# A change to a kernel

A Trainium2 kernel in raw Bass. Each change is traced through the code before it is run; then its result is given, and at the end why.

## The inputs

From the reference program:

~~~python
kernel_name = 'mk_seq_preln_d2_jaxref_r8_1d0784'
~~~

The reference program's inputs, by name, type and shape:

~~~text
L0_attn_x: float32 [2, 1024, 128]
L0_attn_Wq: float32 [128, 128]
L0_attn_Wk: float32 [128, 128]
L0_attn_Wv: float32 [128, 128]
L0_attn_Wo: float32 [128, 128]
L0_attn_W_gamma: float32 [16]
L0_attn_b_gamma: float32 [16]
L0_attn_W_lambda: float32 [16]
L0_attn_b_lambda: float32 [16]
L0_ffn_router_w: float32 [16, 128]
L0_ffn_bias: float32 [16]
L0_ffn_gate_w: float32 [16, 128, 128]
L0_ffn_up_w: float32 [16, 128, 128]
L0_ffn_down_w: float32 [16, 128, 128]
L0_ffn_sh_gate_w: float32 [128, 256]
L0_ffn_sh_up_w: float32 [128, 256]
L0_ffn_sh_down_w: float32 [256, 128]
L1_attn_A: float32 [128, 128]
L1_attn_B: float32 [128, 128]
L1_attn_C: float32 [128, 128]
L1_attn_gamma: float32 [128]
L1_attn_beta: float32 [128]
L1_ffn_q_w: float32 [128, 128]
L1_ffn_q_b: float32 [128]
L1_ffn_k_w: float32 [128, 64]
L1_ffn_k_b: float32 [64]
L1_ffn_v_w: float32 [128, 64]
L1_ffn_v_b: float32 [64]
L1_ffn_o_w: float32 [128, 128]
L1_ffn_o_b: float32 [128]
L1_ffn_router_w: float32 [128, 8]
L1_ffn_router_b: float32 [8]
L1_ffn_w1: float32 [8, 128, 256]
L1_ffn_b1: float32 [8, 256]
L1_ffn_w2: float32 [8, 256, 128]
L1_ffn_b2: float32 [8, 128]
~~~

## The kernel

This version passes the check below. Parts that the changes do not touch are left out, as marked.

~~~python
from contextlib import ExitStack
import concourse.bass as bass
from concourse import mybir
F32 = mybir.dt.float32
I32 = mybir.dt.int32
F16 = mybir.dt.float16
BF16 = mybir.dt.bfloat16
ALU = mybir.AluOpType
ACT = mybir.ActivationFunctionType
AX = mybir.AxisListType.X
B, T, D = 2, 1024, 128
P = 128
NT = B * T // P
TB = T // P
CH = 512
# ... lines 16 to 22 stand in the diff
HG = 4
NHG = H3 // HG
LN_EPS = 1e-5
ZSCALE = 64.0
RSQRT_SEED = float(0x5F3759DF)
class Chain:
    def __init__(self, eng, sem, base=0):
        self.eng, self.sem, self.base, self.n = eng, sem, base, 0
    def __call__(self, ins):
        self.n += 1
        ins.then_inc(self.sem, 1)
        self.eng.wait_ge(self.sem, self.base + self.n)
        return ins
# ... lines 36 to 40 left out
        link(nc.vector.scalar_tensor_tensor(out=t, in0=x, scalar=-0.5, in1=t, op0=ALU.mult, op1=ALU.mult))
        link(nc.vector.scalar_tensor_tensor(out=y, in0=t, scalar=1.5, in1=y, op0=ALU.add, op1=ALU.mult))
def ln_moments(nc, link, stats, small):
    mean, rstd, dif, cv = (small[:, k, :] for k in range(4))
    nc.vector.tensor_tensor(dif, stats[:, :, 1], stats[:, :, 4], ALU.subtract)
    nc.vector.tensor_tensor(mean, stats[:, :, 1], stats[:, :, 4], ALU.add)
    link(nc.vector.tensor_tensor(cv, stats[:, :, 2], stats[:, :, 5], ALU.add))
    nc.vector.tensor_scalar(mean, mean, 0.5, None, ALU.mult)
    nc.vector.tensor_scalar(cv, cv, 1.0 / D, LN_EPS, ALU.mult, ALU.add)
    link(nc.vector.tensor_tensor(dif, dif, dif, ALU.mult))
    link(nc.vector.scalar_tensor_tensor(out=cv, in0=dif, scalar=0.25, in1=cv, op0=ALU.mult, op1=ALU.add))
    rsqrt(nc, link, rstd, cv, dif)
def layer_norm(nc, link, dst, src, stats, small, done, n=NT):
    for i in range(n):
        ins = nc.vector.bn_stats(stats[:, i, :], src[:, i, :])
    link(ins)
    ln_moments(nc, link, stats, small)
# ... lines 58 to 63 stand in the diff
        def sb(name, shape, dt=F32):
            return ctx.enter_context(nc.sbuf_tensor(name, shape, dt))
        def sem(name):
            return ctx.enter_context(nc.semaphore(name))
        banks = ctx.enter_context(nc.psum_tensor("banks", [P, 8, 512], F32))
        ps = [banks[:, i, :] for i in range(8)]
        m = {
            "x": sb("x", [P, NT, D]), "xn": sb("xn", [P, NT, D]), "xT": sb("xT", [P, B * T]),
            "stats": sb("stats", [P, NT, 6]), "small": sb("small", [P, 4, NT]),
            "ident": sb("ident", [P, P]), "banks": banks,
        }
# ... lines 75 to 86 stand in the diff
        stored = sem("stored")
        with nc.Block() as block:
            @block.sync
            def _(sp):
                o = out.rearrange("b (i p) d -> p (b i) d", p=P)
                for c in range(NC):
                    sp.dma_start(o[:, 4 * c:4 * c + 4, :], m["x"][:, 4 * c:4 * c + 4, :]).then_inc(stored, 16)
                sp.wait_ge(stored, 16 * NC)
def scoped(nc, own):
    def sb(name, shape, dt=F32):
        return own.enter_context(nc.sbuf_tensor(name, shape, dt))
    def sem(name):
        return own.enter_context(nc.semaphore(name))
    return sb, sem
def gated_recurrence(nc, own, a, m, g, ps):
    sb, sem = scoped(nc, own)
    x, xn, xT, stats, small, ident = (m[k] for k in ("x", "xn", "xT", "stats", "small", "ident"))
# ... lines 104 to 106 left out
    par = sb("par", [P, 4, H1])
# ... lines 108 to 117 left out
    S = sb("S", [P, 2, T])
    qS = sb("qS", [P, 2, T])
    ld_w, ld_p, ld_o = sem("a_ld_w"), sem("a_ld_p"), sem("a_ld_o")
    dve, xn_done, xT_ps, xT_done = sem("a_dve"), sem("a_xn"), sem("a_xT_ps"), sem("a_xT")
    rep, proj, proj_out, kt_ps, ksq_done, s_done = (sem("a_" + n) for n in
                                                     ("rep", "proj", "proj_out", "kt", "ksq", "s"))
    z_done, th_done, gate_done, exp_ps, rho_out, u_done = (sem("a_" + n) for n in
                                                          ("z", "th", "gate", "exp", "rho", "u"))
    rho_spread, g_spread = sem("a_rho_spread"), sem("a_g_spread")
    k_ps, w_done, S_done, qS_done, o_ps = (sem("a_" + n) for n in ("kps", "w", "S", "qS", "o"))
    def spread(gate):
        return gate.rearrange("p i (h o) -> p (i h) o", o=1).broadcast_to([P, NT * H1, DK])
    with nc.Block() as block:
        @block.sync
        def _(sp):
            xin = a["x"].rearrange("b (i p) d -> p (b i) d", p=P)
            for c in range(NC):
                sp.dma_start(x[:, 4 * c:4 * c + 4, :], xin[:, 4 * c:4 * c + 4, :]).then_inc(g["ld_x"][c], 16)
# ... lines 136 to 182 left out
        def _(pe):
# ... lines 184 to 200 left out
            for c in range(NC):
# ... lines 202 to 207 left out
                for k in range(2):
                    for i in range(4):
                        mm = nc.tensor.transpose(ps[2 * (c % 2) + k][:, P * i:P * i + P],
# ... lines 211 to 217 left out
            def key_column(n):
                if n >= 2:
                    pe.wait_ge(w_done, n - 1)
                for h in range(2):
                    c = T * (n // DK) + CH * h
                    mm = nc.tensor.matmul(ps[2 * (n % 2) + h][:], wk_rep[:, n % DK, :], xT[:, c:c + CH],
# ... lines 224 to 226 left out
            for n in range(B * DK):
# ... lines 228 to 231 left out
                for i in range(TB):
                    mm = nc.tensor.matmul(ps[4 + 2 * b + i // 4][:, P * (i % 4):P * (i % 4) + P],
# ... lines 234 to 237 left out
        def _(ve):
# ... lines 239 to 258 left out
            for k in range(2):
                link(nc.vector.tensor_tensor(gat[:, k], s1[:], bc(2 * k), ALU.mult))
                ins = nc.vector.tensor_tensor(gat[:, k], gat[:, k], bc(2 * k + 1), ALU.add)
                if k == 0:
                    link(ins)
            ins.then_inc(z_done, 1)
            ve.wait_ge(th_done, 1)
# ... lines 266 to 272 left out
            for c in range(NC):
                ve.wait_ge(exp_ps, 2 * c + 2)
                cols = slice(CH * c, CH * c + CH)
                nc.vector.tensor_tensor(uT[:, cols], vT[:, cols], ps[2 * (c % 2) + 1][:], ALU.mult).then_inc(u_done, 1)
            ve.wait_ge(u_done, NC)
            ve.wait_ge(rho_out, NC)
            for n in range(B * DK):
                b = n // DK
                ve.wait_ge(k_ps, n + 1)
                for h in range(2):
                    ins = nc.vector.tensor_tensor(w[:, n % 2, CH * h:CH * h + CH],
                                                  uT[:, T * b + CH * h:T * b + CH * h + CH],
                                                  ps[2 * (n % 2) + h][:], ALU.mult)
                ins.then_inc(w_done, 1)
# ... lines 287 to 289 left out
                nc.vector.tensor_tensor_scan(S[:, n % 2, :], rhoE[:, T * b:T * b + T], w[:, n % 2, :], 0.0,
                                             ALU.mult, ALU.add).then_inc(S_done, 1)
            for b in range(B):
                ve.wait_ge(o_ps, DK * (b + 1))
                for h in range(2):
                    i = TB * b + 4 * h
                    xs = x[:, i:i + 4, :].rearrange("p i d -> p (i d)")
                    nc.vector.tensor_tensor(xs, xs, ps[4 + 2 * b + h][:], ALU.add)
def turn_tiles(nc, eng, ps, src, ident, ready, turned, first=0):
    for i in range(first, first + NT):
        eng.wait_ge(ready, i + 1)
        nc.tensor.transpose(ps[i // 4][:, P * (i % 4):P * (i % 4) + P], src[:, i, :], ident[:]).then_inc(turned, 1)
# ... lines 302 to 308 stand in the diff
    low_g = sb("b_low_g", [P, NG, NG])
    sc = sb("b_sc", [P, NT, E0])
    s = sb("b_s", [P, NT, E0])
    gs = sb("b_gs", [P, 6, NT, NG])
# ... lines 313 to 327 stand in the diff
            sp.dma_start(rw[:], a["router0"]).then_inc(ld_c, 16)
            sp.dma_start(bias[:], a["bias0"].rearrange("(o e) -> o e", o=1).broadcast_to([P, E0])).then_inc(ld_c, 16)
            sp.dma_start(low_e[:].rearrange("p i j -> p (i j)"),
# ... lines 331 to 344 stand in the diff
                act.wait_ge(xT_ps, 4 * c + 4)
                nc.scalar.copy(xT[:, CH * c:CH * c + CH], ps[c][:]).then_inc(xT_done, 1)
            act.wait_ge(logit, 1)
# ... lines 348 to 358 stand in the diff
            pe.wait_ge(ld_c, 64)
            pe.wait_ge(xT_done, NC)
            for i in range(NT):
# ... lines 362 to 393 stand in the diff
            nc.vector.memset(tot[:], 0.0).then_inc(hu_done, 2)
            nc.vector.memset(rk[:], 0.0).then_inc(acc_done, 2)
            layer_norm(nc, link, xn, x, stats, small, xn_done)
            ve.wait_ge(esig, 1)
            flat = lambda t: t.rearrange("p i e -> p (i e)")
            link(nc.vector.tensor_scalar(flat(sc[:]), flat(sc[:]), 1.0, None, ALU.add))
            link(nc.vector.reciprocal(flat(sc[:]), flat(sc[:])))
            link(nc.vector.tensor_tensor(s[:], sc[:], bias[:].rearrange("p (o e) -> p o e", o=1).broadcast_to([P, NT, E0]),
# ... lines 402 to 415 left out
            link(nc.vector.tensor_tensor(s_g, s_g, keep_e, ALU.mult))
            link(nc.vector.tensor_scalar(flat(keep), flat(keep), 1.0, None, ALU.subtract))
            link(nc.vector.tensor_tensor(s_g, s_g, keep_e, ALU.add))
            ranks(nc, link, rk[:], s[:], rank, low_e, E0)
            link(nc.vector.tensor_scalar(flat(rk[:]), flat(rk[:]), float(K0), None, ALU.is_lt))
            link(nc.vector.tensor_tensor(sc[:], sc[:], rk[:], ALU.mult))
            link(nc.vector.tensor_reduce(tot[:], sc[:], AX, ALU.add))
# ... lines 423 to 454 stand in the diff
    other = val.rearrange("p t (o j) -> p t o j", o=1).broadcast_to([P, NT, n, n])
    own = val.rearrange("p t (i o) -> p t i o", o=1).broadcast_to([P, NT, n, n])
    lower = low[:].rearrange("p (o i) j -> p o (i j)", o=1).broadcast_to([P, NT, n * n])
    nc.vector.tensor_tensor(gt, other, own, ALU.is_gt)
    link(nc.vector.tensor_tensor(eq, other, own, ALU.is_equal))
    link(nc.vector.tensor_tensor(scratch[:, 1, :, 0:n * n], scratch[:, 1, :, 0:n * n], lower, ALU.mult))
    link(nc.vector.tensor_tensor(gt, gt, eq, ALU.add))
    link(nc.vector.tensor_reduce(out, gt, AX, ALU.add))
# ... lines 463 to 470 stand in the diff
    gb = sb("c_gb", [P, 2, D])
    h1 = sb("c_h1", [P, RING, B], F16)
# ... lines 473 to 557 stand in the diff
            link(ins)
            ln_moments(nc, link, stats, small)
            for i in range(NT):
                ins = nc.vector.tensor_scalar(xn[:, i, :], ps[i // 4][:, P * (i % 4):P * (i % 4) + P],
                                              small[:, 0, i:i + 1], small[:, 1, i:i + 1], ALU.subtract, ALU.mult)
            link(ins)
            whole = lambda k: gb[:, k, :].rearrange("p (o e) -> p o e", o=1).broadcast_to([P, NT, D])
# ... lines 565 to 567 left out
def attention_experts(nc, own, a, m, g, ps):
    sb, sem = scoped(nc, own)
# ... lines 570 to 576 left out
GROUPS = B * NHG
UNITS = HG * TB
AHEAD = 4
PIECES = 4
PIECE = T // PIECES
TURN_AT = 6
MAX_AT = UNITS - 2
READ = 2 * PIECES
# ... lines 585 to 593 left out
def attention(nc, own, a, m, g, ps, mla):
    sb, sem = scoped(nc, own)
    x, xn, xT, stats, small, ident = (m[k] for k in ("x", "xn", "xT", "stats", "small", "ident"))
# ... lines 597 to 621 left out
    ld_c, dve, xn_done, xT_ps, xT_done = (sem("d_" + n) for n in ("ldc", "dve", "xn", "xT_ps", "xT"))
    qk_ps, qk_done, split, v_ps, v_done, hs_in = (sem("d_" + n) for n in ("qk_ps", "qk", "split", "v_ps", "v", "hs"))
    r_ps, r_out, km_done, qh_done, vs_done = (sem("d_" + n) for n in ("r_ps", "r_out", "km", "qh", "vs"))
    s_ps, s_max, m_done, qm_ps, qm_out = (sem("d_" + n) for n in ("s_ps", "smax", "m", "qm_ps", "qm_out"))
    e_ps, e_done, pv, ot_done, ot_ps, ao_done = (sem("d_" + n) for n in ("e_ps", "e", "pv", "ot", "ot_ps", "ao"))
# ... lines 627 to 640 left out
    with nc.Block() as block:
# ... lines 642 to 701 left out
        def _(pool):
# ... lines 703 to 705 left out
            nc.gpsimd.tensor_tensor(x[:], x[:], xn[:], ALU.add).then_inc(hs_in, 1)
            def one_head_rows(dst, side, n, done):
                for hh in range(HG):
                    src = rows[:, side, bass.ds(n, 1), :].rearrange("p o t -> p (o t)")
                    nc.gpsimd.tensor_tensor(dst[:, hh, :], src, col[:, 3 + hh:4 + hh].broadcast_to([P, T]), ALU.mult).then_inc(done, 1)
# ... lines 711 to 713 left out
            pool.wait_ge(ld_c, LOADS)
# ... lines 715 to 718 left out
            pool.wait_ge(v_done, B)
            pool.wait_ge(vs_done, 1)
            values_of(0, 0)
            def group(n, k, more):
                if more:
                    pool.wait_ge(s_ps, n * (2 * UNITS) + 2 * UNITS)
                    one_head_rows(qh[:, k], 0, n + 2, qh_done)
                pool.wait_ge(e_ps, n * UNITS + 1)
                one_head_rows(km[:, 1 - k], 1, n + 1, km_done)
                pool.wait_ge(pv, n * (TB * PIECES) + (READ + 1))
# ... lines 729 to 735 left out
        def _(pe):
            turn_tiles(nc, pe, ps, xn, ident, xn_done, xT_ps)
            pe.wait_ge(ld_c, LOADS)
            for c in range(NC):
                pe.wait_ge(xT_done, c + 1)
                nc.tensor.matmul(ps[4 + c][:], wqk[:], xT[:, CH * c:CH * c + CH], start=True, stop=True).then_inc(qk_ps, 1)
# ... lines 742 to 745 left out
            def spread(i):
                n, side, h = SPREADS[i]
                c = (n // NHG) * T + CH * h
                if i >= 6:
                    pe.wait_ge(r_out, i - 5)
                for k in range(PARTS):
                    if i < 4:
                        pe.wait_ge(split, PARTS * (c // CH) + k + 1)
# ... lines 754 to 774 stand in the diff
                for h in range(2):
                    nc.tensor.matmul(ps[h][:], idb[:], rows[:, 0, bass.ds(n, 1), CH * h:CH * h + CH].rearrange("p o t -> p (o t)"),
                                     start=True, stop=False, skip_group_check=True)
                    for i in range(4):
                        st = 4 * h + i
                        mm = nc.tensor.matmul(ps[h][:, P * i:P * i + P], mrow[:, st].rearrange("p h c -> p (h c)"), idb[:],
                                              start=False, stop=True, skip_group_check=True)
                    mm.then_inc(qm_ps, 1)
            def weights(n, k, u):
                tt, hh = u // HG, u % HG
                if not isinstance(n, int) or n or u >= 2:
                    pe.wait_ge(e_done, n * UNITS + (u - 1))
                for h in range(2):
                    mm = nc.tensor.matmul(ps[2 + 2 * (u % 2) + h][:], km[:, k, hh, P * tt:P * tt + P],
                                          qm[:, k, CH * h:CH * h + CH], start=True, stop=True)
                mm.then_inc(e_ps, 1)
            def values(n, k, v):
                tt, piece = v // PIECES, v % PIECES
                if piece == 0:
                    pe.wait_ge(e_done, n * UNITS + HG * (tt + 1))
                c = PIECE * piece
                for hh in range(HG):
                    mm = nc.tensor.matmul(ps[6 + c // CH][32 * hh:32 * hh + 32, c % CH:c % CH + PIECE], vs[:, k, tt, hh, :],
# ... lines 798 to 800 left out
                mm.then_inc(pv, 1)
            def turn_outputs(n, seen):
                pe.wait_ge(ot_done, n * 2 + 2)
                pe.wait_ge(s_max, seen)
                for i in range(TB):
                    mm = nc.tensor.transpose(ps[i // 4][:, P * (i % 4):P * (i % 4) + P], ot[:, P * i:P * i + P], ident[:])
                mm.then_inc(ot_ps, 1)
            def group(n, k, before, after):
                seen = lambda u: n * (2 * UNITS) + (2 * UNITS + 2 * (u + AHEAD))
                for u in range(UNITS):
# ... lines 811 to 817 stand in the diff
                        pe.wait_ge(vs_done, n + 2)
                    if u >= PIECES:
# ... lines 820 to 832 stand in the diff
                spread(i)
            pe.wait_ge(qh_done, HG)
            pe.wait_ge(v_done, B)
            done = 4
            for u in range(UNITS):
                scores(0, 0, u)
                while done < len(SPREADS) and done < 4 + (u + 1):
# ... lines 840 to 850 left out
            pe.wait_ge(ao_done, GROUPS - 1)
            turn_outputs(GROUPS - 1, GROUPS * 2 * UNITS)
            pe.wait_ge(ao_done, GROUPS)
            for i in range(NT):
                nc.tensor.transpose(ps[i // 4][0:LAT, P * (i % 4):P * (i % 4) + P], ao[:, i, :], ident[:]).then_inc(aoT_ps, 1)
            for c in range(NC):
                pe.wait_ge(aoT_done, c + 1)
                nc.tensor.matmul(ps[4 + c][:], wo[:], aoT[:, CH * c:CH * c + CH], start=True, stop=True).then_inc(mla_ps, 1)
        @block.vector
        def _(ve):
# ... lines 861 to 863 left out
            for c in range(NC):
# ... lines 865 to 871 left out
                if c == 0:
                    ve.wait_ge(ld_c, LOADS)
                    for b in range(B):
                        ve.wait_ge(v_ps, NT)
                        nc.vector.tensor_tensor(vall[:, NHG * b:NHG * b + NHG].rearrange("p g s h k -> p s g (h k)"),
                                                ps[b][:].rearrange("p (s g e) -> p s g e", s=TB, g=NHG),
                                                vb[:].rearrange("p (o g e) -> p o g e", o=1, g=NHG).broadcast_to([P, TB, NHG, HG * KPH]),
                                                ALU.add).then_inc(v_done, 1)
# ... lines 880 to 931 left out
    sb, sem = scoped(nc, own)
    x, ident = m["x"], m["ident"]
    wt = sb("e_wt", [P, 2, 4, D])
# ... lines 935 to 943 left out
    tot = sb("e_tot", [P, NT])
    combT = sb("e_combT", [E1, B * T])
    act_ = sb("e_act", [P, 2, 2, CH])
    ld_c, ld_w = sem("e_ld_c"), [sem("e_ld_w0"), sem("e_ld_w1")]
    b_cur = sem("e_b_cur")
    dve, logit, arg, ex_done, comb_done = (sem("e_" + n) for n in ("dve", "logit", "arg", "ex", "comb"))
    cT_ps, cT_done, b_ps, h_ps, act_done, y_ps, acc_done = (sem("e_" + n) for n in
                                                           ("cT_ps", "cT", "b_ps", "h", "act", "y", "acc"))
# ... lines 952 to 1006 left out
            def up(k, e, c):
                if k or c >= 2:
                    pe.wait_ge(act_done, e * (2 * NC) + 2 * (c - 1))
                for h in range(2):
                    nc.tensor.matmul(ps[2 * (c % 2) + h][:], wt[:, k, h, :], mla[:, CH * c:CH * c + CH],
                                     start=True, stop=True).then_inc(h_ps, 1)
            def down(k, e, c):
                pe.wait_ge(act_done, e * (2 * NC) + (2 * c + 2))
                pe.wait_ge(acc_done, e * NC + (c + 1))
                for i in range(4):
                    for h in range(2):
                        mm = nc.tensor.matmul(ps[4 + c % 2][:, P * i:P * i + P], act_[:, c % 2, h, P * i:P * i + P],
                                              wt[:, k, 2 + h, :], start=(h == 0), stop=(h == 1))
                mm.then_inc(y_ps, 1)
# ... lines 1021 to 1110 left out
~~~

## The check

Each version is built for the chip and then run in the instruction-level simulator with its race detector on. The run must end, and the outputs must be finite and agree with the reference within bounds. A version can fail by a data race, a semaphore race, a deadlock, NaN or inf, wrong values, a read of memory that it has not written, or a refusal by the build. The simulator fills memory that was never written with NaN and refuses most reads of bytes that still belong to an earlier tile.

## Change 1, to the kernel above

~~~diff
--- before.py
+++ after.py
@@ -16,7 +16,9 @@
 NC = B * T // CH
 H1, DK = 16, 8
 E0, NG, TKG, K0, NSH = 16, 4, 2, 4, 2
-W0 = E0 + NSH
+WR = 4
+SEG = 256
+SEGS = T // SEG
 H3, KPH = 16, 4
 LAT = H3 * KPH
 E1, TOPK = 8, 2
@@ -58,6 +60,9 @@
     for i in range(n):
         nc.vector.tensor_scalar(dst[:, i, :], src[:, i, :], small[:, 0, i:i + 1], small[:, 1, i:i + 1],
                                 ALU.subtract, ALU.mult).then_inc(done, 1)
+def seg_tiles(c):
+    n = SEG // P
+    return [b * TB + c * n + q for b in range(B) for q in range(n)]
 def build(nc, a, out, stage):
     ctx = ExitStack()
     with ctx:
@@ -75,12 +80,15 @@
         g = {"ld_x": [sem(f"ld_x{i}") for i in range(NC)], "ld_id": sem("ld_id")}
         with ExitStack() as own:
             gated_recurrence(nc, own, a, m, g, ps)
-        if stage >= 2:
-            with ExitStack() as own:
-                grouped_experts(nc, own, a, m, g, ps)
-        if stage >= 3:
-            with ExitStack() as own:
-                gelu_recurrence(nc, own, a, m, g, ps)
+        with ExitStack() as both:
+            m["wt"] = both.enter_context(nc.sbuf_tensor("wt", [P, WR, 3, D], F32))
+            m["comb"] = both.enter_context(nc.sbuf_tensor("comb", [P, NT, E0], F32))
+            if stage >= 2:
+                with ExitStack() as own:
+                    grouped_experts(nc, own, a, m, g, ps)
+            if stage >= 3:
+                with ExitStack() as own:
+                    gelu_recurrence(nc, own, a, m, g, ps)
         if stage >= 4:
             with ExitStack() as own:
                 attention_experts(nc, own, a, m, g, ps)
@@ -302,7 +310,8 @@
 def grouped_experts(nc, own, a, m, g, ps):
     sb, sem = scoped(nc, own)
     x, xn, xT, stats, small, ident = (m[k] for k in ("x", "xn", "xT", "stats", "small", "ident"))
-    wt = sb("b_wt", [P, 2, 3, D])
+    wt, comb = m["wt"], m["comb"]
+    wsh = sb("b_wsh", [P, NSH, 3, D])
     rw = sb("b_rw", [P, E0])
     bias = sb("b_bias", [P, E0])
     low_e = sb("b_low_e", [P, E0, E0])
@@ -313,15 +322,15 @@
     rank = sb("b_rank", [P, 2, NT, E0 * E0])
     rk = sb("b_rk", [P, NT, E0])
     tot = sb("b_tot", [P, NT])
-    comb = sb("b_comb", [P, NT, W0])
     th = sb("b_th", [P, 2, CH])
-    act_ = sb("b_act", [P, 4, CH])
-    ld_c, ld_w = sem("b_ld_c"), [sem("b_ld_w0"), sem("b_ld_w1")]
+    act_ = sb("b_act", [P, 2, CH])
+    ld_c, ld_s, ld_w = sem("b_ld_c"), sem("b_ld_s"), [sem(f"b_ld_w{j}") for j in range(WR)]
     dve, xn_done, xT_ps, xT_done = sem("b_dve"), sem("b_xn"), sem("b_xT_ps"), sem("b_xT")
     logit, esig = sem("b_logit"), sem("b_esig")
-    h_ps, u_ps, th_done, hu_done, h_free, y_ps, acc_done = (sem("b_" + n) for n in
-                                                          ("h", "u", "th", "hu", "hfree", "y", "acc"))
+    h_ps, u_ps, th_done, hu_done, y_ps, acc_done = (sem("b_" + n) for n in ("h", "u", "th", "hu", "y", "acc"))
     gtmp = sem("b_gtmp")
+    SHARED = NSH * NC
+    first = xT[:].rearrange("p (b t) -> p b t", b=B)[:, :, 0:SEG]
     with nc.Block() as block:
         @block.sync
         def _(sp):
@@ -331,14 +340,16 @@
                          a["low_e"].rearrange("(o e) -> o e", o=1).broadcast_to([P, E0 * E0])).then_inc(ld_c, 16)
             sp.dma_start(low_g[:].rearrange("p i j -> p (i j)"),
                          a["low_g"].rearrange("(o e) -> o e", o=1).broadcast_to([P, NG * NG])).then_inc(ld_c, 16)
-            w = a["moe0"].rearrange("(f k) r c -> k f r c", k=2)
-            for k in range(2):
-                sp.dma_start(wt[:, k].rearrange("p m c -> p (m c)"), w[k, 0]).then_inc(ld_w[k], 16)
-            with nc.sync.Fori(1, W0 // 2) as f:
-                for k in range(2):
-                    sp.wait_ge(y_ps, f * (2 * NC) + (k - 1) * NC)
-                    sp.dma_start(wt[:, k].rearrange("p m c -> p (m c)"),
-                                 w[k, bass.ds(f, 1)].rearrange("o r c -> r (o c)")).then_inc(ld_w[k], 16)
+            for k in range(NSH):
+                sp.dma_start(wsh[:, k].rearrange("p m c -> p (m c)"), a["moe0"][E0 + k]).then_inc(ld_s, 16)
+            w = a["moe0"][0:E0].rearrange("(f k) r c -> k f r c", k=WR)
+            for j in range(WR):
+                sp.dma_start(wt[:, j].rearrange("p m c -> p (m c)"), w[j, 0]).then_inc(ld_w[j], 16)
+            with nc.sync.Fori(1, E0 // WR) as f:
+                for j in range(WR):
+                    sp.wait_ge(y_ps, f * WR + (SHARED - WR + j + 1))
+                    sp.dma_start(wt[:, j].rearrange("p m c -> p (m c)"),
+                                 w[j, bass.ds(f, 1)].rearrange("o r c -> r (o c)")).then_inc(ld_w[j], 16)
         @block.scalar
         def _(act):
             for c in range(NC):
@@ -348,11 +359,13 @@
             nc.scalar.activation(sc[:].rearrange("p i e -> p (i e)"), ps[4][:, 0:NT * E0], ACT.Exp,
                                  scale=-1.0).then_inc(esig, 1)
             nc.scalar.preload_act_table(ACT.Tanh)
-            with nc.scalar.Fori(0, W0) as e:
-                for c in range(NC):
-                    act.wait_ge(h_ps, e * NC + (c + 1))
-                    act.wait_ge(hu_done, e * NC + (c + 1))
-                    nc.scalar.activation(th[:, c % 2, :], ps[c % 2][:], ACT.Tanh, scale=0.5).then_inc(th_done, 1)
+            def half_tanh(n, k):
+                act.wait_ge(h_ps, n + 1)
+                act.wait_ge(hu_done, n + 1)
+                nc.scalar.activation(th[:, k, :], ps[k][:], ACT.Tanh, scale=0.5).then_inc(th_done, 1)
+            with nc.scalar.Fori(0, (SHARED + E0) // 2) as f:
+                for k in range(2):
+                    half_tanh(f * 2 + k, k)
         @block.tensor
         def _(pe):
             turn_tiles(nc, pe, ps, xn, ident, xn_done, xT_ps)
@@ -362,32 +375,38 @@
                 mm = nc.tensor.matmul(ps[4][:, E0 * i:E0 * i + E0], xT[:, P * i:P * i + P], rw[:], start=True, stop=True)
             mm.then_inc(logit, 1)
             pe.wait_ge(esig, 1)
-            def up(k, e, c):
-                pe.wait_ge(hu_done, e * NC + (c + 1))
-                nc.tensor.matmul(ps[c % 2][:], wt[:, k, 0, :], xT[:, CH * c:CH * c + CH], start=True,
-                                 stop=True).then_inc(h_ps, 1)
-                nc.tensor.matmul(ps[2 + c % 2][:], wt[:, k, 1, :], xT[:, CH * c:CH * c + CH], start=True,
-                                 stop=True).then_inc(u_ps, 1)
-            def down(k, e, c):
-                pe.wait_ge(hu_done, e * NC + (c + 3))
-                pe.wait_ge(acc_done, e * NC + (c + 1))
+            def up(n, k, w, cols):
+                pe.wait_ge(hu_done, n + 1)
+                nc.tensor.matmul(ps[k][:], w[:, 0, :], cols, start=True, stop=True).then_inc(h_ps, 1)
+                nc.tensor.matmul(ps[2 + k][:], w[:, 1, :], cols, start=True, stop=True).then_inc(u_ps, 1)
+            def down(n, k, w):
+                pe.wait_ge(hu_done, n + 3)
+                pe.wait_ge(acc_done, n + 1)
                 for i in range(4):
-                    mm = nc.tensor.matmul(ps[4 + c % 2][:, P * i:P * i + P], act_[:, c, P * i:P * i + P],
-                                          wt[:, k, 2, :], start=True, stop=True)
+                    mm = nc.tensor.matmul(ps[4 + k][:, P * i:P * i + P], act_[:, k, P * i:P * i + P],
+                                          w[:, 2, :], start=True, stop=True)
                 mm.then_inc(y_ps, 1)
-                return mm
-            with nc.tensor.Fori(0, W0 // 2) as f:
-                for k in range(2):
-                    e = f * 2 + k
-                    pe.wait_ge(ld_w[k], f * 16 + 16)
-                    up(k, e, 0)
-                    up(k, e, 1)
-                    down(k, e, 0)
-                    up(k, e, 2)
-                    down(k, e, 1)
-                    up(k, e, 3)
-                    down(k, e, 2)
-                    down(k, e, 3)
+            pe.wait_ge(ld_s, 16 * NSH)
+            for n in range(SHARED):
+                c = n % NC
+                up(n, n % 2, wsh[:, n // NC], xT[:, CH * c:CH * c + CH])
+                if n:
+                    down(n - 1, 1 - n % 2, wsh[:, (n - 1) // NC])
+            pe.wait_ge(ld_w[0], 16)
+            up(SHARED, 0, wt[:, 0], first)
+            down(SHARED - 1, 1, wsh[:, NSH - 1])
+            with nc.tensor.Fori(0, E0 // WR - 1) as f:
+                for j in range(WR):
+                    nxt = (j + 1) % WR
+                    pe.wait_ge(ld_w[nxt], f * 16 + (16 if j + 1 < WR else 32))
+                    up(f * WR + (SHARED + j + 1), (j + 1) % 2, wt[:, nxt], first)
+                    down(f * WR + (SHARED + j), j % 2, wt[:, j])
+            for j in range(WR):
+                n = SHARED + E0 - WR + j
+                if j + 1 < WR:
+                    pe.wait_ge(ld_w[j + 1], 16 * (E0 // WR))
+                    up(n + 1, (j + 1) % 2, wt[:, j + 1], first)
+                down(n, j % 2, wt[:, j])
         @block.vector
         def _(ve):
             link = Chain(ve, dve)
@@ -423,32 +442,38 @@
             link(nc.vector.tensor_scalar(tot[:], tot[:], 1e-20, None, ALU.add))
             link(nc.vector.reciprocal(tot[:], tot[:]))
             link(nc.vector.tensor_scalar(tot[:], tot[:], 1.25, None, ALU.mult))
-            nc.vector.tensor_tensor(comb[:, :, 0:E0], sc[:],
-                                    tot[:].rearrange("p (i o) -> p i o", o=1).broadcast_to([P, NT, E0]), ALU.mult)
-            link(nc.vector.memset(comb[:, :, E0:W0], 0.5))
-            def silu(e, c):
-                ve.wait_ge(th_done, e * NC + (c + 1))
-                nc.vector.scalar_tensor_tensor(out=act_[:, c, :], in0=th[:, c % 2, :], scalar=1.0, in1=ps[c % 2][:],
+            link(nc.vector.tensor_tensor(comb[:], sc[:], tot[:].rearrange("p (i o) -> p i o", o=1).broadcast_to([P, NT, E0]),
+                                         ALU.mult))
+            def silu(n, k):
+                ve.wait_ge(th_done, n + 1)
+                nc.vector.scalar_tensor_tensor(out=act_[:, k, :], in0=th[:, k, :], scalar=1.0, in1=ps[k][:],
                                                op0=ALU.add, op1=ALU.mult).then_inc(gtmp, 1)
-                ve.wait_ge(u_ps, e * NC + (c + 1))
-                ve.wait_ge(gtmp, e * NC + (c + 1))
-                nc.vector.tensor_tensor(act_[:, c, :], act_[:, c, :], ps[2 + c % 2][:], ALU.mult).then_inc(hu_done, 1)
-            def accumulate(e, c):
-                ve.wait_ge(y_ps, e * NC + (c + 1))
-                for i in range(4 * c, 4 * c + 4):
-                    ins = nc.vector.scalar_tensor_tensor(out=x[:, i, :], in0=ps[4 + c % 2][:, P * (i % 4):P * (i % 4) + P],
-                                                         scalar=comb[:, i, bass.ds(e, 1)], in1=x[:, i, :],
-                                                         op0=ALU.mult, op1=ALU.add)
+                ve.wait_ge(u_ps, n + 1)
+                ve.wait_ge(gtmp, n + 1)
+                nc.vector.tensor_tensor(act_[:, k, :], act_[:, k, :], ps[2 + k][:], ALU.mult).then_inc(hu_done, 1)
+            def accumulate(n, k, tiles, weight):
+                ve.wait_ge(y_ps, n + 1)
+                for q, i in enumerate(tiles):
+                    ins = nc.vector.scalar_tensor_tensor(out=x[:, i, :], in0=ps[4 + k][:, P * q:P * q + P],
+                                                         scalar=weight(i), in1=x[:, i, :], op0=ALU.mult, op1=ALU.add)
                 ins.then_inc(acc_done, 1)
-            with nc.vector.Fori(0, W0) as e:
-                silu(e, 0)
-                silu(e, 1)
-                accumulate(e, 0)
-                silu(e, 2)
-                accumulate(e, 1)
-                silu(e, 3)
-                accumulate(e, 2)
-                accumulate(e, 3)
+            def shared(n):
+                accumulate(n, n % 2, range(4 * (n % NC), 4 * (n % NC) + 4), lambda i: 0.5)
+            def expert(n, k, e):
+                accumulate(n, k, seg_tiles(0), lambda i: comb[:, i, bass.ds(e, 1)])
+            silu(0, 0)
+            for n in range(1, SHARED):
+                silu(n, n % 2)
+                shared(n - 1)
+            silu(SHARED, 0)
+            shared(SHARED - 1)
+            with nc.vector.Fori(0, E0 // 2 - 1) as f:
+                for k in range(2):
+                    silu(f * 2 + (SHARED + 1 + k), 1 - k)
+                    expert(f * 2 + (SHARED + k), k, f * 2 + k)
+            silu(SHARED + E0 - 1, 1)
+            expert(SHARED + E0 - 2, 0, E0 - 2)
+            expert(SHARED + E0 - 1, 1, E0 - 1)
 def ranks(nc, link, out, val, scratch, low, n):
     gt = scratch[:, 0, :, 0:n * n].rearrange("p t (i j) -> p t i j", j=n)
     eq = scratch[:, 1, :, 0:n * n].rearrange("p t (i j) -> p t i j", j=n)
@@ -463,8 +488,12 @@
 def gelu_recurrence(nc, own, a, m, g, ps):
     sb, sem = scoped(nc, own)
     x, xn, xT, stats, small, ident = (m[k] for k in ("x", "xn", "xT", "stats", "small", "ident"))
+    wt, comb = m["wt"], m["comb"]
     HALF = 32
     RING = 2 * HALF
+    SLOT = RING // WR
+    ROUNDS = SEG // RING
+    GATE, TANH, UP, GATED, HIDDEN, DOWN, ADD = 0, 2, 4, 4, 8, 10, 12
     wABC = sb("c_w", [P, 3, D])
     A12 = sb("c_A12", [P, 2, D], F16)
     A1f = sb("c_A1f", [P, D])
@@ -473,85 +502,199 @@
     h2 = sb("c_h2", [P, RING, B], F16)
     hf = sb("c_hf", [P, RING, B])
     hall = sb("c_hall", [P, B, T])
-    ld_w, dve, xn_done, xT_ps, xT_done = (sem("c_" + n) for n in ("ldw", "dve", "xn", "xT_ps", "xT"))
+    xc = sb("c_xc", [P, 4, D])
+    cc = sb("c_cc", [P, 4, E0])
+    nx = sb("c_nx", [P, 4, D])
+    nxT = sb("c_nxT", [P, B, SEG])
+    stats4 = sb("c_stats4", [P, 4, 6])
+    small4 = sb("c_small4", [P, 4, 4])
+    th = sb("c_th", [P, 4, P])
+    hid = sb("c_hid", [P, 4, P])
+    ld_a, ld_w = sem("c_lda"), [sem(f"c_ld_w{j}") for j in range(WR)]
+    dve, nx_done, nxT_ps, nxT_done, xc_in = (sem("c_" + n) for n in ("dve", "nx", "nxT_ps", "nxT", "xc"))
     zero, split, h1_done, hf_done, h2_done, z_ps, kept = (sem("c_" + n) for n in
                                                          ("zero", "split", "h1", "hf", "h2", "z", "kept"))
-    y_ps, nrm, out_done = sem("c_y"), sem("c_nrm"), sem("c_out")
-    xs = xT[:].rearrange("p (b t) -> p t b", b=B)
+    gate_ps, up_ps, down_ps, th_done, gated, hid_done, added = (sem("c_" + n) for n in
+                                                               ("gate", "up", "down", "th", "gated", "hid", "added"))
+    y_ps, nrm = sem("c_y"), sem("c_nrm")
+    xv = x[:].rearrange("p (b c q) d -> p c b q d", b=B, q=SEG // P)
+    cv = comb[:].rearrange("p (b c q) e -> p c b q e", b=B, q=SEG // P)
+    pairs = lambda t: t[:].rearrange("p (b q) d -> p b q d", b=B)
+    def chunks(engine, body):
+        with engine.Fori(0, SEGS - 1) as c:
+            body(c, True)
+        body(SEGS - 1, False)
     with nc.Block() as block:
         @block.sync
         def _(sp):
             for k, name in enumerate(("AT", "BT", "CT")):
-                sp.dma_start(wABC[:, k, :], a[name]).then_inc(ld_w, 16)
+                sp.dma_start(wABC[:, k, :], a[name]).then_inc(ld_a, 16)
             for k, name in enumerate(("gamma", "beta")):
-                sp.dma_start(gb[:, k, :], a[name].rearrange("(o e) -> o e", o=1).broadcast_to([P, D])).then_inc(ld_w, 16)
+                sp.dma_start(gb[:, k, :], a[name].rearrange("(o e) -> o e", o=1).broadcast_to([P, D])).then_inc(ld_a, 16)
+            w = a["moe0"][0:E0].rearrange("(f k) r c -> k f r c", k=WR)
+            with nc.sync.Fori(0, SEGS - 1) as c:
+                with nc.sync.Fori(0, E0 // WR) as f:
+                    for j in range(WR):
+                        sp.wait_ge(down_ps, c * (4 * E0) + f * (4 * WR) + 4 * (j + 1))
+                        sp.dma_start(wt[:, j].rearrange("p m c -> p (m c)"),
+                                     w[j, bass.ds(f, 1)].rearrange("o r c -> r (o c)")).then_inc(ld_w[j], 16)
         @block.scalar
         def _(act):
-            for c in range(NC):
-                act.wait_ge(xT_ps, 4 * c + 4)
-                nc.scalar.copy(xT[:, CH * c:CH * c + CH], ps[c][:]).then_inc(xT_done, 1)
             nc.scalar.preload_act_table(ACT.Gelu)
-            with nc.scalar.Fori(0, T // RING) as r:
-                for s in range(RING):
-                    if s % HALF == 0:
-                        act.wait_ge(kept, r * 2 + (s // HALF + 1))
-                    z = ps[4 + 2 * (s // HALF) + s % 2][:, B * (s % HALF // 2):B * (s % HALF // 2) + B]
-                    act.wait_ge(z_ps, r * RING + (s + 1))
-                    nc.scalar.activation(h1[:, s, :], z, ACT.Gelu, scale=1.0 / ZSCALE).then_inc(h1_done, 1)
-                    nc.scalar.activation(hf[:, s, :], z, ACT.Gelu, scale=1.0 / ZSCALE).then_inc(hf_done, 1)
+            def chunk(c, beside):
+                act.wait_ge(nxT_ps, c + 1)
+                nc.scalar.copy(nxT[:].rearrange("p b t -> p (b t)"), ps[0][:]).then_inc(nxT_done, 1)
+                with nc.scalar.Fori(0, ROUNDS) as r:
+                    steps = c * SEG + r * RING
+                    tiles = c * (4 * E0) + r * (4 * WR)
+                    for s in range(RING):
+                        if s % HALF == 0:
+                            act.wait_ge(kept, c * (2 * ROUNDS) + r * 2 + (s // HALF + 1))
+                        z = ps[4 + 2 * (s // HALF) + s % 2][:, B * (s % HALF // 2):B * (s % HALF // 2) + B]
+                        act.wait_ge(z_ps, steps + (s + 1))
+                        nc.scalar.activation(h1[:, s, :], z, ACT.Gelu, scale=1.0 / ZSCALE).then_inc(h1_done, 1)
+                        nc.scalar.activation(hf[:, s, :], z, ACT.Gelu, scale=1.0 / ZSCALE).then_inc(hf_done, 1)
+                        i = s % SLOT - TANH
+                        if beside and 0 <= i < 4:
+                            act.wait_ge(gate_ps, tiles + (4 * (s // SLOT) + 2 * (i // 2) + 2))
+                            nc.scalar.activation(th[:, i, :], ps[i // 2][:, P * (i % 2):P * (i % 2) + P], ACT.Tanh,
+                                                 scale=0.5).then_inc(th_done, 1)
+            chunks(nc.scalar, chunk)
         @block.gpsimd
         def _(pool):
             nc.gpsimd.memset(hall[:, 0, 0:2], 0.0).then_inc(kept, 2)
-            with nc.gpsimd.Fori(0, T // RING) as r:
-                for k in range(2):
-                    pool.wait_ge(hf_done, r * RING + HALF * (k + 1))
-                    nc.gpsimd.tensor_copy(hall[:, :, bass.ds(r * RING + k * HALF, HALF)],
-                                          hf[:, HALF * k:HALF * k + HALF, :].rearrange("p t b -> p b t")).then_inc(kept, 1)
+            def chunk(c, beside):
+                if beside:
+                    pool.wait_ge(nx_done, c * 4 + 4)
+                    nc.gpsimd.tensor_copy(pairs(xc), xv[:, bass.ds(c + 1, 1)].rearrange("p o b q d -> p (o b) q d")).then_inc(xc_in, 1)
+                    nc.gpsimd.tensor_copy(pairs(cc), cv[:, bass.ds(c + 1, 1)].rearrange("p o b q d -> p (o b) q d")).then_inc(xc_in, 1)
+                with nc.gpsimd.Fori(0, ROUNDS) as r:
+                    for k in range(2):
+                        pool.wait_ge(hf_done, c * SEG + r * RING + HALF * (k + 1))
+                        nc.gpsimd.tensor_copy(hall[:, :, bass.ds(c * SEG + r * RING + k * HALF, HALF)],
+                                              hf[:, HALF * k:HALF * k + HALF, :].rearrange("p t b -> p b t")).then_inc(kept, 1)
+                if beside:
+                    pool.wait_ge(added, c * (4 * E0) + (4 * E0 + 4))
+                    nc.gpsimd.tensor_copy(xv[:, bass.ds(c + 1, 1)].rearrange("p o b q d -> p (o b) q d"), pairs(xc)).then_inc(xc_in, 1)
+            chunks(nc.gpsimd, chunk)
         @block.tensor
         def _(pe):
-            turn_tiles(nc, pe, ps, xn, ident, xn_done, xT_ps)
-            pe.wait_ge(xT_done, NC)
             pe.wait_ge(zero, 2)
             pe.wait_ge(split, 1)
             def inputs(k, par, t0):
-                nc.tensor.matmul(ps[4 + 2 * k + par][:, 0:HALF], wABC[:, 1, :], xs[:, bass.ds(t0, HALF // 2, step=2), :],
+                nc.tensor.matmul(ps[4 + 2 * k + par][:, 0:HALF], wABC[:, 1, :],
+                                 nxT[:].rearrange("p b t -> p t b")[:, bass.ds(t0, HALF // 2, step=2), :],
                                  start=True, stop=True, skip_group_check=True)
-            with nc.tensor.Fori(0, T // RING) as r:
-                inputs(0, 0, r * RING)
-                inputs(0, 1, r * RING + 1)
-                for s in range(RING):
-                    prev = (s - 1) % RING
-                    z = ps[4 + 2 * (s // HALF) + s % 2][:, B * (s % HALF // 2):B * (s % HALF // 2) + B]
-                    pe.wait_ge(h1_done, r * RING + (s + 1))
-                    nc.tensor.matmul(z, A12[:, 1, :], h1[:, prev, :], start=False, stop=True, skip_group_check=True)
-                    nc.tensor.matmul(z, A12[:, 0, :], h1[:, prev, :], start=False, stop=True, skip_group_check=True)
-                    pe.wait_ge(h2_done, r * RING + (s + 1))
-                    nc.tensor.matmul(z, A12[:, 0, :], h2[:, prev, :], start=False, stop=True,
-                                     skip_group_check=True).then_inc(z_ps, 1)
-                    if s in (4, 5):
-                        inputs(1, s % 2, r * RING + (HALF + s % 2))
+            def beside_step(s, c, r, tiles):
+                j, w = s // SLOT, s % SLOT
+                before = tiles + 4 * j
+                if GATE <= w < GATE + 4 or UP <= w < UP + 4:
+                    up = w >= UP
+                    i = w % 4
+                    if w == GATE:
+                        pe.wait_ge(ld_w[j], c * (16 * (E0 // WR)) + r * 16 + 16)
+                        pe.wait_ge(added, before + 4)
+                    t = c * SEG + ((i // 2) * T + SEG + P * (i % 2))
+                    nc.tensor.matmul(ps[2 * up + i // 2][:, P * (i % 2):P * (i % 2) + P], wt[:, j, int(up), :],
+                                     xT[:, bass.ds(t, P)], start=True, stop=True).then_inc(up_ps if up else gate_ps, 1)
+                elif DOWN <= w < DOWN + 4:
+                    i = w - DOWN
+                    pe.wait_ge(hid_done, before + (2 * (i // 2) + 2))
+                    nc.tensor.matmul(ps[i // 2][:, P * (i % 2):P * (i % 2) + P], hid[:, i, :], wt[:, j, 2, :],
+                                     start=True, stop=True).then_inc(down_ps, 1)
+            def chunk(c, beside):
+                for i in range(4):
+                    pe.wait_ge(nx_done, c * 4 + (i + 1))
+                    mm = nc.tensor.transpose(ps[0][:, P * i:P * i + P], nx[:, i, :], ident[:])
+                mm.then_inc(nxT_ps, 1)
+                with nc.tensor.Fori(0, ROUNDS) as r:
+                    steps = c * SEG + r * RING
+                    tiles = c * (4 * E0) + r * (4 * WR)
+                    pe.wait_ge(nxT_done, c + 1)
+                    inputs(0, 0, r * RING)
+                    inputs(0, 1, r * RING + 1)
+                    for s in range(RING):
+                        prev = (s - 1) % RING
+                        z = ps[4 + 2 * (s // HALF) + s % 2][:, B * (s % HALF // 2):B * (s % HALF // 2) + B]
+                        pe.wait_ge(h1_done, steps + (s + 1))
+                        nc.tensor.matmul(z, A12[:, 1, :], h1[:, prev, :], start=False, stop=True, skip_group_check=True)
+                        nc.tensor.matmul(z, A12[:, 0, :], h1[:, prev, :], start=False, stop=True, skip_group_check=True)
+                        pe.wait_ge(h2_done, steps + (s + 1))
+                        nc.tensor.matmul(z, A12[:, 0, :], h2[:, prev, :], start=False, stop=True,
+                                         skip_group_check=True).then_inc(z_ps, 1)
+                        if beside:
+                            beside_step(s, c, r, tiles)
+                        if s in (SLOT - 2, SLOT - 1):
+                            inputs(1, s % 2, r * RING + (HALF + s % 2))
+            chunks(nc.tensor, chunk)
+            pe.wait_ge(kept, T // HALF + 2)
             for i in range(NT):
-                if i == 0:
-                    pe.wait_ge(kept, T // HALF + 2)
                 hp = hall[:].rearrange("p b t -> p (b t)")[:, P * i:P * i + P]
                 nc.tensor.matmul(ps[i // 4][:, P * (i % 4):P * (i % 4) + P], hp, wABC[:, 2, :],
                                  start=True, stop=True).then_inc(y_ps, 1)
         @block.vector
         def _(ve):
-            link = Chain(ve, dve)
+            NORM = 15
             nc.vector.memset(h1[:, RING - 1, :], 0.0).then_inc(h1_done, 1)
             nc.vector.memset(h2[:, RING - 1, :], 0.0).then_inc(h2_done, 1)
             nc.vector.memset(hf[:, RING - 1, :], 0.0).then_inc(zero, 2)
-            layer_norm(nc, link, xn, x, stats, small, xn_done)
-            ve.wait_ge(ld_w, 80)
+            nc.vector.memset(th[:], 0.0).then_inc(down_ps, 4)
+            nc.vector.memset(hid[:], 0.0).then_inc(added, 4)
+            def norm(n, link, tiles):
+                for i in range(4):
+                    ins = nc.vector.bn_stats(stats4[:, i, :], tiles[i])
+                link(ins)
+                ln_moments(nc, link, stats4, small4)
+                for i in range(4):
+                    nc.vector.tensor_scalar(nx[:, i, :], tiles[i], small4[:, 0, i:i + 1], small4[:, 1, i:i + 1],
+                                            ALU.subtract, ALU.mult).then_inc(nx_done, 1)
+                assert link.n == NORM
+            norm(0, Chain(ve, dve), [x[:, i, :] for i in seg_tiles(0)])
+            link = Chain(ve, dve, NORM)
+            ve.wait_ge(ld_a, 80)
             link(nc.vector.tensor_scalar(wABC[:, 0:2], wABC[:, 0:2], ZSCALE, None, ALU.mult))
             link(nc.vector.tensor_copy(A12[:, 0, :], wABC[:, 0, :]))
             link(nc.vector.tensor_copy(A1f[:], A12[:, 0, :]))
             nc.vector.tensor_tensor(A12[:, 1, :], wABC[:, 0, :], A1f[:], ALU.subtract).then_inc(split, 1)
-            with nc.vector.Fori(0, T // RING) as r:
-                for s in range(RING):
-                    ve.wait_ge(hf_done, r * RING + (s + 1))
-                    nc.vector.tensor_tensor(h2[:, s, :], hf[:, s, :], h1[:, s, :], ALU.subtract).then_inc(h2_done, 1)
+            LINKS = NORM + link.n
+            def beside_step(s, c, r, tiles):
+                j, w = s // SLOT, s % SLOT
+                before = tiles + 4 * j
+                if GATED <= w < GATED + 4:
+                    i = w - GATED
+                    ve.wait_ge(th_done, before + (2 * (i // 2) + 2))
+                    nc.vector.scalar_tensor_tensor(out=hid[:, i, :], in0=th[:, i, :], scalar=1.0,
+                                                   in1=ps[i // 2][:, P * (i % 2):P * (i % 2) + P],
+                                                   op0=ALU.add, op1=ALU.mult).then_inc(gated, 1)
+                elif HIDDEN <= w < HIDDEN + 4:
+                    i = w - HIDDEN
+                    ve.wait_ge(up_ps, before + (2 * (i // 2) + 2))
+                    ve.wait_ge(gated, before + (i + 1))
+                    nc.vector.tensor_tensor(hid[:, i, :], hid[:, i, :], ps[2 + i // 2][:, P * (i % 2):P * (i % 2) + P],
+                                            ALU.mult).then_inc(hid_done, 1)
+                elif ADD <= w < ADD + 4:
+                    i = w - ADD
+                    if s == ADD:
+                        ve.wait_ge(xc_in, c * 3 + 2)
+                    ve.wait_ge(down_ps, before + (2 * (i // 2) + 6))
+                    nc.vector.scalar_tensor_tensor(out=xc[:, i, :], in0=ps[i // 2][:, P * (i % 2):P * (i % 2) + P],
+                                                   scalar=cc[:, i, bass.ds(r * WR + j, 1)], in1=xc[:, i, :],
+                                                   op0=ALU.mult, op1=ALU.add).then_inc(added, 1)
+            def chunk(c, beside):
+                with nc.vector.Fori(0, ROUNDS) as r:
+                    steps = c * SEG + r * RING
+                    tiles = c * (4 * E0) + r * (4 * WR)
+                    for s in range(RING):
+                        ve.wait_ge(hf_done, steps + (s + 1))
+                        nc.vector.tensor_tensor(h2[:, s, :], hf[:, s, :], h1[:, s, :], ALU.subtract).then_inc(h2_done, 1)
+                        if beside:
+                            beside_step(s, c, r, tiles)
+                if beside:
+                    ve.wait_ge(added, c * (4 * E0) + (4 * E0 + 4))
+                    norm(c + 1, Chain(ve, dve, c * NORM + LINKS), [xc[:, i, :] for i in range(4)])
+            chunks(nc.vector, chunk)
+            link = Chain(ve, dve, LINKS + (SEGS - 1) * NORM)
+            ve.wait_ge(xc_in, 3 * (SEGS - 1))
             for i in range(NT):
                 ve.wait_ge(y_ps, i + 1 if i % 4 else i + 4)
                 ins = nc.vector.bn_stats(stats[:, i, :], ps[i // 4][:, P * (i % 4):P * (i % 4) + P])
@@ -754,21 +897,21 @@
                     mm = nc.tensor.matmul(bank_of(i)[:], sel[:, n % NHG, side, k, :], part[:, k, c:c + CH],
                                           start=(k == 0), stop=(k == PARTS - 1))
                 mm.then_inc(r_ps, 1)
-            def scores(n, k, u):
-                for h in range(2):
+            def scores(n, k, u, halves=(0, 1)):
+                for h in halves:
                     if not isinstance(n, int) or n or u:
                         pe.wait_ge(s_max, n * (2 * UNITS) + (2 * u + h - 1))
                     nc.tensor.matmul(ps[h][:], qh[:, k, u % HG, P * (u // HG):P * (u // HG) + P],
                                      rows[:, 1, bass.ds(n, 1), CH * h:CH * h + CH].rearrange("p o t -> p (o t)"),
                                      start=True, stop=True).then_inc(s_ps, 1)
-            def scores_after(n, k, u, after):
+            def scores_after(n, k, u, after, h):
                 if u + AHEAD < UNITS:
                     if after >= 1:
-                        scores(n + 1, 1 - k, u + AHEAD)
+                        scores(n + 1, 1 - k, u + AHEAD, (h,))
                 elif after >= 2:
-                    if u + AHEAD == UNITS:
+                    if u + AHEAD == UNITS and h == 0:
                         pe.wait_ge(qh_done, n * HG + 3 * HG)
-                    scores(n + 2, k, u + AHEAD - UNITS)
+                    scores(n + 2, k, u + AHEAD - UNITS, (h,))
             def q_and_max(n, seen):
                 pe.wait_ge(m_done, n + 1)
                 pe.wait_ge(s_max, seen)
@@ -811,7 +954,20 @@
                     if u == 0:
                         pe.wait_ge(qm_out, n * 2 + 2)
                         pe.wait_ge(km_done, n * HG + HG)
+                    if before and u == TURN_AT:
+                        turn_outputs(n - 1, seen(u) if after else GROUPS * 2 * UNITS)
+                    if not (before and u == TURN_AT) and not (after and u == MAX_AT + 1):
+                        scores_after(n, k, u, after, 0)
                     weights(n, k, u)
+                    if before and u == TURN_AT:
+                        pe.wait_ge(ao_done, n)
+                        scores_after(n, k, u, after, 0)
+                    if after and u == MAX_AT + 1:
+                        pe.wait_ge(qm_out, n * 2 + 4)
+                        scores_after(n, k, u, after, 0)
+                        scores_after(n, k, u, after, 1)
+                    else:
+                        scores_after(n, k, u, after, 1)
                     if before and u < PIECES:
                         values(n - 1, 1 - k, UNITS - PIECES + u)
                     if u == PIECES:
@@ -820,13 +976,6 @@
                         if before and u in (PIECES, PIECES + 2):
                             pe.wait_ge(ot_done, n * 2 - 1 + (u - PIECES) // 2)
                         values(n, k, u - PIECES)
-                    if before and u == TURN_AT:
-                        turn_outputs(n - 1, seen(u) if after else GROUPS * 2 * UNITS)
-                    if before and u == TURN_AT and after:
-                        pe.wait_ge(ao_done, n)
-                    if u == MAX_AT + 1 and after:
-                        pe.wait_ge(qm_out, n * 2 + 4)
-                    scores_after(n, k, u, after)
                     if u == MAX_AT and after:
                         q_and_max(n + 1, seen(u + 1) if after == 2 else GROUPS * 2 * UNITS)
             for i in range(4):
~~~

### Trace

**Step 1. Hunks in order.**
- Constants: `W0` is removed. `WR=4`, `SEG=256`, `SEGS=4` and `seg_tiles` are added (tiles 0, 1, 8, 9 for c=0).
- `build`: `wt` [P,4,3,D] and `comb` [P,16,16] now span both blocks.
- `grouped_experts`: buffer `wsh`, `act_` cut from 4 slots to 2, semaphores `ld_s` and `ld_w[4]`, `h_free` dropped. There are 24 items: 8 shared items of 512 columns, then 16 experts on segment 0. Banks 0-5.
- `gelu_recurrence`: four chunks. Expert work for chunk c+1 runs beside the steps on banks 0-3, with z on banks 4-7. New `xc`, `cc`, `nx`, `nxT`, `th`, `hid` and their semaphores.
- `attention`: `scores` is split into halves and placed around `weights`; `turn_outputs` and the `qm_out` wait move.

**Step 2. Grouped weights.** Slots load once, then for f=1..3 under `sp.wait_ge(y_ps, f * WR + (SHARED - WR + j + 1))`. At f=1, j=0 this is 9, so down(8), the last reader of slot 0, has completed. At f=3, j=3 it is 20, which is down(19). The tensor engine asks `ld_w[0]` for 32 at f=0, j=3, and `ld_w[1]` to `ld_w[3]` for 64 in the tail; four loads of 16 reach 64. `ld_s` is waited at its full 32. Closed.

**Step 3. Banks and the smaller `act_`.** `hu_done` and `acc_done` start at 2. up(n) waits `hu_done` n+1, so silu(n-2) has left banks k and 2+k. Could silu(n) overwrite `act_` slot k before down(n-2) reads it? silu(2) follows shared(0), which waits `y_ps` 1. silu(10) follows expert(8), which waits 9. That wait closes it. The scalar loop makes 12 trips of two, giving 24 items.

**Step 4. Accumulation into `x` on the vector queue.** `shared` moves over different tiles, but every `expert` uses tiles 0, 1, 8, 9. Does expert(n) finish writing `x` before expert(n+1) reads it? At f=0 the order is silu(9), expert(8), silu(10), expert(9). Inside silu(10), `ve.wait_ge(gtmp, n + 1)` waits for a vector instruction issued after expert(8), which bounds that write. At f=6, k=1: silu(22), expert(21). The tail is:
`silu(SHARED + E0 - 1, 1)`
`expert(SHARED + E0 - 2, 0, E0 - 2)`
`expert(SHARED + E0 - 1, 1, E0 - 1)`
So silu(23), expert(22) and expert(23) run with no silu between the last two. The only wait there is `y_ps` 24. It comes from down(23), which waits `hu_done` 26 (silu 23) and `acc_done` 24. The latter is 2 plus 22 accumulations, items 0..21. expert(22) would bring 25, which nobody requires before expert(23).

expert(22) therefore writes `x[:, 0, :]`, and expert(23) takes it as `in1` with three other vector instructions between and no semaphore. The Trainium skill's VectorE page says the drain does not make a same-engine read-after-write safe, although it measured that one intervening operation removed the stale read on silicon. The printed code waits on its own engine between dependent vector operations (`Chain`, `gtmp`). A detector that orders by semaphores sees this pair unordered. The old tail, `accumulate(e, 2)` then `accumulate(e, 3)`, touched different tiles.

**Step 5. Gelu weight loads.** `down_ps` begins at 4 by the `th` memset. Load m waits for 4(m+1), meaning expert m-1 has finished. That is late, but it needs nothing from expert m. `ld_w[j]` is waited at c*64+r*16+16, matching one load per round. The tensor engine's own increments follow `ld_w`, hence the memset, so the threshold 4 has one source.

**Step 6. One slot of 16 steps.** Gates go at w=0..3, and scalar tanh at w=2..5 waits for pairs. Vector `GATED` at 4..7 waits `th_done` pairs, and `HIDDEN` at 8..11 waits `up_ps` pairs from 4..7. Downs at 10..13 wait `hid_done` pairs, and adds at 12..15 wait `down_ps` +6, allowing for the initial 4. Each pair shares one bank, so no bank has two engines at once: down i=0 waits for both reads of bank 0. The next gate waits `added` before+4. The add at w=15 needs only step 15's `hf_done`, already produced, so there is no cycle. `xc` is re-read 16 steps later, after a self wait on `gated`. Closed, in contrast with step 4.

**Step 7. Chunk edges.** Transposes to bank 0 wait `nx_done`, after all adds. The scalar copy waits `nxT_ps`, and gates follow `nxT_done`. `inputs` reaches local column 192+33+30=255, inside `SEG`. `kept` at c*8+2r+1 is the previous round's first half plus the initial 2, and the end value 34 is right. `xT` column: c=2, i=3 gives 512+1024+256+128=1920, ending at 2048. `first` orders b then t, matching `seg_tiles(0)`.

**Step 8. Pool copies and chain.** `xc_in` rises by 3 per chunk; vector waits c*3+2 and finally 9. GpSimd's copy-out reads `xc`, and its next copy-in writes `xc` after a `nx_done` wait that does not include the copy-out. This is a write after a read on the same cores and partitions, each core taking its instructions in turn: a weaker suspicion than step 4. `norm` asserts 15 links: four are printed outside `rsqrt`, leaving 11 for it. Part of `rsqrt` is left out; 2 plus three times 3 would fit. `LINKS`=18, with bases c*15+18 and 63, is consistent.

**Step 9. Attention.** scores half h still waits 2u+h-1, the previous max on its bank. At u=6 `turn_outputs` waits seen(6), covering units to 9, all already issued. `ao_done` is waited after weights(6), before the first new score. At u=31 both halves follow `qm_out`. The vector and scalar order there is left out, so no cycle can be shown.

**Step 10. Operands and space.** The scalar `0.5` and the [P,1] slices of `comb` and `cc` are ordinary operands, with one PSUM input each. New buffers are a few KiB each, partly offset by `act_`. No refusal appears.

**Step 11. Weighing.** The counts agree almost everywhere. The one gap on every schedule is the last pair of experts: expert(23) reads `x` tiles that expert(22) writes, with no semaphore covering it. The forecast is a reported data race there. The doubt is whether the detector accepts in-order vector instructions at that distance.

Verdict before the run: it fails with a data race (chance of passing: 36 in 100).

### Result

The version failed with a data race.

~~~text
RaceCondition: Single-core race (core 0)
READ(x) without proper synchronization with prior op WRITE(x) which is DVE instruction #357, but this READ is only synchronized with DVE instructions through #356.
Prior Instruction I-1348 : DVE TensorScalarPtr wait:S[b_y]>=23 out=[dt.float32@x_set:[[2048, 128], [1, 128]]] in=[dt.float32@banks_set+2048:[[4096, 128], [1, 128]], dt.float32@comb_set+14:[[256, 128], [1, 1]], dt.float32@x_set:[[2048, 128], [1, 128]]] op0=AluOpType.mult reverse0=False op1=AluOpType.add reverse1=False apply_transpose=False is_tensor_scalar_addr=False is_scalar_tensor_tensor=True is_tensor_tensor_scan=False negate_second_output=False 
Current Instruction I-1353 : DVE TensorScalarPtr wait:S[b_y]>=24 out=[dt.float32@x_set:[[2048, 128], [1, 128]]] in=[dt.float32@banks_set+2560:[[4096, 128], [1, 128]], dt.float32@comb_set+15:[[256, 128], [1, 1]], dt.float32@x_set:[[2048, 128], [1, 128]]] op0=AluOpType.mult reverse0=False op1=AluOpType.add reverse1=False apply_transpose=False is_tensor_scalar_addr=False is_scalar_tensor_tensor=True is_tensor_tensor_scan=False negate_second_output=False 
~~~

## Why change 1 failed

Another version passed the same check. Against the failing version:

~~~diff
--- before.py
+++ after.py
@@ -453,6 +453,7 @@
                 nc.vector.tensor_tensor(act_[:, k, :], act_[:, k, :], ps[2 + k][:], ALU.mult).then_inc(hu_done, 1)
             def accumulate(n, k, tiles, weight):
                 ve.wait_ge(y_ps, n + 1)
+                ve.wait_ge(acc_done, n + 2)
                 for q, i in enumerate(tiles):
                     ins = nc.vector.scalar_tensor_tensor(out=x[:, i, :], in0=ps[4 + k][:, P * q:P * q + P],
                                                          scalar=weight(i), in1=x[:, i, :], op0=ALU.mult, op1=ALU.add)
@@ -566,8 +567,10 @@
             def chunk(c, beside):
                 if beside:
                     pool.wait_ge(nx_done, c * 4 + 4)
-                    nc.gpsimd.tensor_copy(pairs(xc), xv[:, bass.ds(c + 1, 1)].rearrange("p o b q d -> p (o b) q d")).then_inc(xc_in, 1)
-                    nc.gpsimd.tensor_copy(pairs(cc), cv[:, bass.ds(c + 1, 1)].rearrange("p o b q d -> p (o b) q d")).then_inc(xc_in, 1)
+                    if c:
+                        pool.wait_ge(xc_in, 3 * c)
+                    nc.gpsimd.tensor_copy(pairs(xc), xv[:, c + 1]).then_inc(xc_in, 1)
+                    nc.gpsimd.tensor_copy(pairs(cc), cv[:, c + 1]).then_inc(xc_in, 1)
                 with nc.gpsimd.Fori(0, ROUNDS) as r:
                     for k in range(2):
                         pool.wait_ge(hf_done, c * SEG + r * RING + HALF * (k + 1))
@@ -575,8 +578,9 @@
                                               hf[:, HALF * k:HALF * k + HALF, :].rearrange("p t b -> p b t")).then_inc(kept, 1)
                 if beside:
                     pool.wait_ge(added, c * (4 * E0) + (4 * E0 + 4))
-                    nc.gpsimd.tensor_copy(xv[:, bass.ds(c + 1, 1)].rearrange("p o b q d -> p (o b) q d"), pairs(xc)).then_inc(xc_in, 1)
-            chunks(nc.gpsimd, chunk)
+                    nc.gpsimd.tensor_copy(xv[:, c + 1], pairs(xc)).then_inc(xc_in, 1)
+            for c in range(SEGS):
+                chunk(c, c < SEGS - 1)
         @block.tensor
         def _(pe):
             pe.wait_ge(zero, 2)
~~~

The message names the pair: I-1348, `b_y` >= 23, scalar at `comb` +14, bank 4, is the first tile of `expert(SHARED + E0 - 2, 0, E0 - 2)`. I-1353, `b_y` >= 24, `comb` +15, bank 5, is the first tile of expert(23). Both address tile 0 of `x`, because every expert uses `seg_tiles(0)`. I-1353 reads as `in1` what I-1348 writes.

The only wait between them is `ve.wait_ge(y_ps, n + 1)`. down(23) had waited `hu_done` 26, that is silu(23), likely the message's #356, and `acc_done` 24, which is 2 plus items 0 to 21. expert(22) begins at #357 and is not covered. In the loop a silu between two experts waits on `gtmp`, which covers the earlier expert; the tail has no silu there.

The rule, from the message, is that vector queue order is not synchronization. `ve.wait_ge(acc_done, n + 2)` asks for 25 at n = 23, reached only when expert(22)'s last instruction completes. It is a real order, so a cure.

The chip would likely be unharmed: three vector instructions lie between, and the VectorE page measured that one intervening operation removes the stale read. There the message is stricter than the page.

The trace in hindsight. The forecast was right. Step 4 decided it: same tiles, no silu between the last two experts, `acc_done` 24 against the needed 25. Step 6 is false in "needs only step 15's `hf_done`": the add at w=15 also waits `down_ps` at before + 8. Step 10 is false in "New buffers are a few KiB each": `cc` is 256 bytes and `small4` 64 bytes per partition.

Step 8's weaker suspicion, copy-out then copy-in of `xc`, is not in the passing version, which adds `pool.wait_ge(xc_in, 3 * c)`; whether the checker would object without it is not run. So step 11's "The one gap on every schedule" misses this pair, which also lacks a semaphore.

The result settles step 11's doubt about the detector. Step 8's `rsqrt` count guessed at left-out lines; step 9 left an order open.

To carry over. When a change makes successive accumulations on the vector engine hit the same tiles, check the loop's peeled tail for a semaphore wait that covers the earlier one, or an explicit drain, between each pair, since a wait inside an interleaved step may have been the only order.
